# A change to a kernel

A Trainium2 kernel in Tile. Each change is traced through the code before it is run; then its result is given, and at the end why.

## The kernel

This version passes the check below. Parts that the changes do not touch are left out, as marked.

~~~python
import math
from contextlib import ExitStack
import concourse.bass as bass
import concourse.tile as tile
from concourse import mybir
from concourse.masks import make_identity
from concourse._compat import with_exitstack
F32 = mybir.dt.float32
I32 = mybir.dt.int32
BF16 = mybir.dt.bfloat16
AF = mybir.ActivationFunctionType
ALU = mybir.AluOpType
AX = mybir.AxisListType
PSUM = bass.MemoryType.PSUM
DRAM = bass.MemoryType.DRAM
P = 128
S = 32
T = 256
D = 256
RANK = 8
NKV, QPK, HD = 4, 4, 16
NE, FF = 8, 512
NTOK = S * T
NJ = NTOK // P
NSG = NJ // 4
CAP = int(math.ceil(NTOK * 2 / NE * 1.25))
BLK = 256
SURE = CAP // T
PACK = NJ // 4
NR = 3 * 4 * SURE
EARLYB = 11
NB = 2 * NTOK // BLK + NE - 1 + EARLYB - 8
PLANS = (54, 62, NB)
AHEAD = 20
HALF = 3.2
EARLY = 3
IDBASE = NTOK
DR = D + NE
X1, X2, RS, NM, WX = 0, DR, 2 * DR, 2 * DR + 1, 2 * DR + 2
NEG = -3.0e38
EPS = 1e-5
@with_exitstack
def block_kernel(ctx: ExitStack, tc: tile.TileContext, a: dict, out: bass.AP):
    nc = tc.nc
    const = ctx.enter_context(tc.tile_pool(name="const", bufs=1))
    dram = ctx.enter_context(tc.tile_pool(name="dram", bufs=1, space=DRAM))
    xx_d = dram.tile([T, S, WX], F32, name="xx_d")
    z2_d = dram.tile([NTOK, D], F32, name="z2_d")
    res_d = dram.tile([NSG, P, 4 * D], F32, name="res_d")
    y_d = dram.tile([2 * NTOK + P, D], F32, name="y_d")
    fac_d = dram.tile([S, RANK, 2 * D + NE], F32, name="fac_d")
    ident = const.tile([P, P], F32, name="ident")
    make_identity(nc, ident)
    neghalf = const.tile([P, 4], F32, name="neghalf")
    nc.vector.memset(neghalf, -0.5)
    ones_f = const.tile([P, P], F32, name="ones_f")
    nc.vector.memset(ones_f, 1.0)
    rwp = const.tile([P, 2, NE], F32, name="rwp")
    wp2 = const.tile([P, 2, DR], F32, name="wp2")
    rsum_wb = const.tile([P, 2, NE], F32, name="rsum_wb")
    def load(pool, name, shape, src, eng=None):
        t = pool.tile(shape, F32, name=name)
        (eng or nc.sync).dma_start(out=t, in_=src)
        return t
    def rstd_of(pool, mv, n, parts=P):
        ve = pool.tile([P, n], F32, name="ve")
        nc.gpsimd.tensor_scalar(ve[:parts], mv[:parts, :, 1], EPS, None, ALU.add)
        rs = pool.tile([P, n], F32, name="rs")
        nc.gpsimd.tensor_tensor(rs[:parts], ve[:parts], neghalf[:parts, :n], ALU.pow)
        return rs
    def stats(pool, mv, i, src, parts=P):
        st = pool.tile([P, nc.vector.BN_STATS_DIM], F32, name="st")
        nc.vector.bn_stats(st[:parts], src)
        nc.vector.bn_aggr(mv[:parts, i, :], st[:parts])
    xxp = ctx.enter_context(tc.tile_pool(name="xxp", bufs=EARLY))
    live2 = [{} for _ in range(NSG)]
    with ExitStack() as c1:
        k1 = c1.enter_context(tc.tile_pool(name="k1", bufs=1))
        w1 = c1.enter_context(tc.tile_pool(name="w1", bufs=2))
        pa = c1.enter_context(tc.tile_pool(name="pa", bufs=2, space=PSUM))
        live = [{} for _ in range(S)]
        def halves(name, src):
            return load(k1, name, [P, 2, src.shape[1]], src.rearrange("(c p) o -> p c o", p=P))
        def load_x(s, which=("xt", "xs")):
            v = live[s]
            if "xt" in which:
                v["xt"] = w1.tile([P, 2, T], F32, name="xt", bufs=4)
                nc.sync.dma_start(
                    out=v["xt"], in_=a["x_t"][s].rearrange("(c p) t -> p c t", p=P)
                )
            if "xs" in which:
                v["xs"] = w1.tile([P, 2, D], F32, name="xs", bufs=6)
                nc.sync.dma_start(
                    out=v["xs"], in_=a["x"][s].rearrange("(c p) d -> p c d", p=P)
                )
        head = c1.enter_context(ExitStack())
        head.enter_context(tc.manual_schedule())
        cond = load(k1, "cond", [S, D], a["cond"])
        w1t = halves("w1t", a["cond_w1t"])
        vec = load(k1, "vec", [P, 2, 5], a["vec"])
        w2t = halves("w2t", a["cond_w2t"])
        wq, wk = halves("wq", a["wq"]), halves("wk", a["wk"])
        load_x(0, "xt")
        c2w1 = halves("c2w1", a["c2_w1"])
        wv, wot = halves("wv", a["wv"]), halves("wot", a["wot"])
        c2mem = k1.tile([P, S // 2 * (2 * D + NE)], F32, name="c2mem")
        c2w2 = c2mem[:, : 4 * RANK * D].rearrange("p (f c o) -> p f c o", f=2, c=2)
        abt = c2mem.rearrange("p (n e) -> p n e", n=S // 2)
        fac = k1.tile([S, 2, RANK * D], F32, name="fac")
        def load_c2w2(f):
            nc.sync.dma_start(
                out=c2w2[:, f],
                in_=a["c2_w2"].rearrange("(c p) (f o) -> p f c o", p=P, f=2)[:, f],
            )
        load_c2w2(1)
        nc.sync.dma_start(
            out=fac.rearrange("s f o -> s (f o)"), in_=a["c2_b2"].to_broadcast([S, 2 * RANK * D])
        )
        load_x(0, "xs")
        load_x(1, "xt")
        rw = halves("rw", a["rw"])
        ln = load(const, "ln", [P, 2, 4], a["ln"])
        load_c2w2(0)
        load_x(1, "xs")
        load_x(2)
        base_t = halves("base_t", a["base_t"])
        base = k1.tile([P, 2, DR], F32, name="base")
        nc.sync.dma_start(
            out=base[:, :, :D], in_=a["base"].rearrange("(c p) o -> p c o", p=P)
        )
        for s in range(3, 5):
            load_x(s)
        nc.sync.dma_start(out=wp2[:, :, :D], in_=a["wp2"])
        wp2t = load(k1, "wp2t", [P, 2, 2, P], a["wp2t"].rearrange("(c p) g k -> p c g k", p=P))
        cb1, cb2, c2b1, lng, lnb = (vec[:, :, i] for i in range(5))
        gate1 = k1.tile([P, 2, S], F32, name="gate1")
        m_qk = k1.tile([P, 2, D], F32, name="m_qk")
        w_vo = k1.tile([P, 2, D], F32, name="w_vo")
        cmask = k1.tile([P, 3, P], F32, name="cmask")
        nc.gpsimd.memset(cmask, 0.0)
        for blk in (0, 2):
            nc.gpsimd.affine_select(
                out=cmask[:, blk, :], in_=cmask[:, blk, :], compare_op=ALU.is_ge,
                fill=NEG, base=0, pattern=[[-1, P]], channel_multiplier=1,
            )
        def dense(w, src):
            ps = pa.tile([P, 2, S], F32, name="ps_d", tag="b")
            for m in range(2):
                for c in range(2):
                    nc.tensor.matmul(
                        ps[:, m, :], lhsT=w[:, c, m * P : (m + 1) * P], rhs=src[:, c, :],
                        start=(c == 0), stop=(c == 1),
                    )
            return ps
        def turned(src):
            ps = pa.tile([P, 2, S], F32, name="ps_c", tag="d")
            for c in range(2):
                nc.tensor.transpose(ps[:, c, :], src[:, c * P : (c + 1) * P], ident[:S, :S])
            return ps
        def gates():
            cond_t = k1.tile([P, 2, S], F32, name="cond_t")
            nc.vector.tensor_copy(cond_t, turned(cond))
            ps = dense(w1t, cond_t)
            yield
            pre = k1.tile([P, 2, S], F32, name="pre")
            sg = k1.tile([P, 2, S], F32, name="sg")
            for c in range(2):
                nc.vector.tensor_scalar(
                    pre[:, c, :], ps[:, c, :], cb1[:, c : c + 1], None, ALU.add
                )
            nc.scalar.activation(sg, pre, AF.Sigmoid)
            hid = k1.tile([P, 2, S], F32, name="hid")
            nc.vector.tensor_tensor(hid, pre, sg, ALU.mult)
            yield
            ps = dense(w2t, hid)
            for c in range(2):
                nc.scalar.activation(
                    gate1[:, c, :], ps[:, c, :], AF.Sigmoid, bias=cb2[:, c : c + 1]
                )
            nc.vector.tensor_scalar(gate1, gate1, 1.0, None, ALU.add)
            yield
        def folded(dst, lhs, rhs, scale):
            ps = pa.tile([P, 2, D], F32, name="ps_w", tag="c")
            for m in range(2):
                for c in range(2):
                    nc.tensor.matmul(
                        ps[:, m, :], lhsT=lhs[:, c, m * P : (m + 1) * P], rhs=rhs[:, c, :],
                        start=(c == 0), stop=(c == 1),
                    )
            nc.vector.tensor_scalar(dst, ps, scale, None, ALU.mult)
        hg = k1.tile([P, 2, S], F32, name="hg")
        def condition():
            mv = k1.tile([P, 1, 2], F32, name="mv")
            stats(k1, mv, 0, cond, S)
            rs = rstd_of(k1, mv, 1, S)
            yield
            zc = k1.tile([S, D], F32, name="zc")
            nc.vector.tensor_scalar(
                zc, cond, mv[:S, 0, 0:1], rs[:S, 0:1], ALU.subtract, ALU.mult
            )
            ps = turned(zc)
            ae_t = k1.tile([P, 2, S], F32, name="ae_t")
            for c in range(2):
                nc.vector.tensor_scalar(
                    ae_t[:, c, :], ps[:, c, :], lng[:, c : c + 1], lnb[:, c : c + 1],
                    ALU.mult, ALU.add,
                )
            yield
            ps = dense(c2w1, ae_t)
            for c in range(2):
                nc.scalar.activation(hg[:, c, :], ps[:, c, :], AF.Gelu, bias=c2b1[:, c : c + 1])
            yield
        def factors(f, part):
            o = slice(512 * part, 512 * (part + 1))
            pf = pa.tile([P, 512], F32, name="ps_f", tag="d")
            for c in range(2):
                nc.tensor.matmul(
                    pf[:S], lhsT=hg[:, c, :], rhs=c2w2[:, f, c, o], start=(c == 0), stop=(c == 1)
# ... lines 219 to 226 left out
        rwb = k1.tile([P, 2, 2, NE], F32, name="rwb")
        def routed():
# ... lines 229 to 234 left out
            p_f = pa.tile([P, 2, RANK, S], F32, name="p_bt", tag="d")
# ... lines 236 to 239 left out
            bt = w1.tile([P, 2, S, RANK], F32, name="x1t")
# ... lines 241 to 243 left out
            p_r = pa.tile([P, S * RANK], F32, name="p_r", tag="d")
# ... lines 245 to 249 left out
            br = k1.tile([NE, S * RANK], F32, name="br")
            nc.vector.tensor_copy(br, p_r[:NE])
            yield
            p_t = pa.tile([P, 2, NE], F32, name="p_rt", tag="d")
# ... lines 254 to 257 left out
            brt = k1.tile([P, 2, NE], F32, name="brt")
# ... lines 259 to 263 left out
        def turned_factors(lo, hi):
            for e in range(2):
                for m in range(2):
                    q = 32 * (2 * e + m)
                    nc.sync.dma_start(
                        out=abt[q : q + RANK, lo:hi],
                        in_=fac_d.rearrange("(n e) r d -> e r n d", e=2)[e][:, lo:hi],
                    )
        def routed_base():
            p_b = pa.tile([P, 2, NE], F32, name="p_b", tag="d")
            for m in range(2):
                for c in range(2):
                    nc.tensor.matmul(
                        p_b[:, m, :], lhsT=base_t[:, c, m * P : (m + 1) * P], rhs=rwp[:, c, :],
                        start=(c == 0), stop=(c == 1),
                    )
            nc.vector.tensor_tensor(base[:, :, D:], p_b, rwp, ALU.add)
        def routed2(rwb):
            p_w = pa.tile([P, 2, NE], F32, name="p_w", tag="d")
# ... lines 283 to 289 left out
            p_c = pa.tile([P, 2, NE], F32, name="p_c", tag="d")
# ... lines 291 to 295 left out
        def scale_y(s):
            v = live[s]
            yt = v["yt"] = w1.tile([P, 2, T], F32, name="yt")
            for c in range(2):
                nc.scalar.activation(
                    yt[:, c, :], v["xt"][:, c, :], AF.Copy, scale=gate1[:, c, s : s + 1]
                )
        def project(s):
            project_z(s)
            project_v(s)
        def project_z(s):
            v = live[s]
            yt = v["yt"]
            p_z = pa.tile([P, 2, T], F32, name="p_z", tag="b")
            for m in range(2):
                for c in range(2):
                    nc.tensor.matmul(
                        p_z[:, m, :], lhsT=m_qk[:, c, m * P : (m + 1) * P], rhs=yt[:, c, :],
                        start=(c == 0), stop=(c == 1),
                    )
            zt = v["zt"] = w1.tile([P, 2, T], F32, name="zt")
            nc.vector.tensor_copy(zt, p_z)
        def project_v(s):
            v = live[s]
            yt = v["yt"]
            p_v = pa.tile([P, 2, D], F32, name="p_v", tag="c")
            for t in range(2):
                for c in range(2):
                    nc.tensor.matmul(
                        p_v[:, t, :], lhsT=yt[:, c, t * P : (t + 1) * P], rhs=w_vo[:, c, :],
                        start=(c == 0), stop=(c == 1),
                    )
            vs = v["vs"] = w1.tile([P, 2, D], F32, name="vs")
            nc.scalar.copy(vs, p_v)
        def layers(s):
            v = live[s]
            layer = v["layer"] = w1.tile([P, 2, DR], F32, name="layer")
            ps = [pa.tile([P, DR], F32, name=f"p_l{m}", tag="d") for m in range(2)]
            for m in range(2):
                q = slice(32 * (2 * (s % 2) + m), 32 * (2 * (s % 2) + m) + RANK)
                nc.tensor.matmul(
                    ps[m], lhsT=abt[q, s // 2, m * P : (m + 1) * P], rhs=abt[q, s // 2, D:],
                    start=True, stop=True,
                )
            for m in range(2):
                nc.vector.tensor_tensor(layer[:, m, :], ps[m], base[:, m, :], ALU.add)
        rows = []
        for i in range(3):
            t = k1.tile([P, 2, WX], F32, name=f"o12_{i}")
            nc.gpsimd.memset(t[:, :, D:DR], 0.0)
            rows.append(t)
        def softmax(s):
            v = live[s]
            yt, zt = v["yt"], v["zt"]
            p_s = pa.tile([P, 3, P], F32, name="p_s", tag="b")
# ... lines 351 to 360 left out
            sc = v["sc"] = w1.tile([P, 3, P], F32, name="sc")
            nc.vector.tensor_tensor(sc, p_s, cmask, ALU.add)
            nmax = w1.tile([P, 2], F32, name="nmax")
            nc.vector.tensor_reduce(nmax[:, 0:1], sc[:, 0, :], AX.X, ALU.max, negate=True)
            nc.vector.tensor_reduce(nmax[:, 1:2], sc[:, 1:3, :], AX.XY, ALU.max, negate=True)
            ssum = w1.tile([P, 2], F32, name="ssum")
# ... lines 367 to 371 left out
            rsum = v["rsum"] = w1.tile([P, 2], F32, name="rsum")
            nc.vector.reciprocal(rsum, ssum)
        def transpose_p(s):
            v = live[s]
            p_t = pa.tile([P, 3, P], F32, name="p_t", tag="a")
            for blk in range(3):
                nc.tensor.transpose(p_t[:, blk, :], v["sc"][:, blk, :], ident)
            pt = v["pt"] = w1.tile([P, 3, P], F32, name="pt")
            nc.scalar.copy(pt, p_t)
        def attend(s):
            v = live[s]
            pt, vs = v["pt"], v["vs"]
            p_o = pa.tile([P, 2, D], F32, name="p_o", tag="c")
# ... lines 385 to 396 left out
        def transpose_x1(s):
            v = live[s]
            p_y = pa.tile([P, 2, T], F32, name="p_y", tag="a")
            for c in range(2):
                for t in range(2):
                    nc.tensor.transpose(
                        p_y[:, c, t * P : (t + 1) * P], v["o12"][:, t, c * P : (c + 1) * P],
                        ident,
                    )
            x1t = v["x1t"] = w1.tile([P, 2, T], F32, name="x1t")
            nc.scalar.copy(x1t, p_y)
        def low_rank(s):
            v = live[s]
            o12 = v["o12"]
            mv = w1.tile([P, 2, 2], F32, name="mv1")
            for t in range(2):
                p_2 = pa.tile([P, DR], F32, name="p_2", tag="c")
                for c in range(2):
                    nc.tensor.matmul(
                        p_2, lhsT=v["x1t"][:, c, t * P : (t + 1) * P],
                        rhs=v["layer"][:, c, :], start=(c == 0), stop=(c == 1),
                    )
                nc.vector.tensor_tensor(o12[:, t, X2:RS], p_2, o12[:, t, :DR], ALU.add)
                stats(w1, mv, t, o12[:, t, X2 : X2 + D])
            ve = w1.tile([P, 2], F32, name="ve")
            nc.gpsimd.tensor_scalar(ve, mv[:, :, 1], EPS, None, ALU.add)
            nc.gpsimd.tensor_tensor(o12[:, :, RS], ve, neghalf[:, :2], ALU.pow)
            nc.vector.scalar_tensor_tensor(
                o12[:, :, NM], mv[:, :, 0], -1.0, o12[:, :, RS], ALU.mult, ALU.mult
            )
            nc.gpsimd.dma_start(
                out=xx_d[:, s, :].rearrange("(t p) e -> p t e", p=P), in_=o12
            )
        cst = head.enter_context(tc.tile_pool(name="cst", bufs=1))
        gate, hidden_c, router = gates(), condition(), routed()
        next(gate)
        next(hidden_c)
        next(gate)
        next(hidden_c)
        next(gate)
        scale_y(0)
        folded(m_qk, wq, wk, 1.0 / 16.0)
        next(hidden_c)
        project_z(0)
        folded(w_vo, wv, wot, 1.0)
        bothp = const.tile([P, 1 + NE * NJ], BF16, name="both")
        both = bothp[:, 1:].rearrange("p (e j) -> p e j", e=NE)
        nc.vector.memset(bothp[:, 0:1], 0.0)
        fresh = const.tile([P, NE, NJ], BF16, name="fresh")
        nc.vector.memset(fresh, 1.0)
        nc.vector.memset(fresh[:, :, 0], 0.0)
        scale_g = const.tile([P, NSG], F32, name="scale_g")
        nc.gpsimd.iota(
            scale_g, pattern=[[1, NSG]], base=1, channel_multiplier=0,
            allow_small_or_imprecise_dtypes=True,
        )
        nc.vector.reciprocal(scale_g, scale_g)
        rev = const.tile([P, NE], F32, name="rev")
        nc.gpsimd.iota(
            rev, pattern=[[-1, NE]], base=NE, channel_multiplier=0,
            allow_small_or_imprecise_dtypes=True,
        )
        softmax(0)
        project_v(0)
        scale_y(1)
        factors(1, 0)
        def bf(name, src):
            t = const.tile(src.shape, BF16, name=name)
            nc.vector.tensor_copy(t, src)
            return t
        same = cst.tile([P, 4, S], F32, name="same")
        lowb = cst.tile([P, 4, S], F32, name="lowb")
        nc.vector.memset(lowb, 0.0)
        for b in range(4):
            q = slice(32 * b, 32 * b + 32)
            nc.vector.tensor_copy(
                same[q], ident[q, q].unsqueeze(1).to_broadcast([S, 4, S])
            )
            if b < 3:
                nc.vector.tensor_copy(
                    lowb[q, b + 1 :, :], ident[q, q].unsqueeze(1).to_broadcast([S, 3 - b, S])
                )
        lows = cst.tile([P, 4, S], F32, name="lows")
        nc.gpsimd.memset(lows, 1.0)
        for b in range(4):
            q = slice(32 * b, 32 * b + 32)
            nc.gpsimd.affine_select(
                out=lows[q], in_=lows[q], compare_op=ALU.is_gt, fill=0.0, base=0,
                pattern=[[0, 4], [1, S]], channel_multiplier=-1,
            )
        ones = cst.tile([P, P], F32, name="ones")
        nc.vector.memset(ones, 1.0)
        lowp = cst.tile([P, P], F32, name="lowp")
        nc.gpsimd.affine_select(
            out=lowp, in_=ones, compare_op=ALU.is_gt, fill=0.0, base=0,
            pattern=[[1, P]], channel_multiplier=-1,
        )
        factors(1, 1)
        icolf = cst.tile([P, P], F32, name="icolf")
        nc.gpsimd.iota(
            icolf, pattern=[[1, P]], base=0, channel_multiplier=0,
            allow_small_or_imprecise_dtypes=True,
        )
        same = bf("same_b", same).rearrange("p b s -> p (b s)")
        lowb = bf("lowb_b", lowb).rearrange("p b s -> p (b s)")
        lows = bf("lows_b", lows).rearrange("p b s -> p (b s)")
        ones = bf("ones_b", ones)
        lowp = bf("lowp_b", lowp)
        irowf = cst.tile([P, 2 * NB], F32, name="irowf")
        nc.gpsimd.iota(
            irowf, pattern=[[1, 2 * NB]], base=0, channel_multiplier=0,
            allow_small_or_imprecise_dtypes=True,
        )
        icol = bf("icol_b", icolf.unsqueeze(2).to_broadcast([P, P, 8]))
        irow = bf("irow_b", irowf)
        factors(1, 2)
        freshg = const.tile([P, NE, NSG + 1], BF16, name="freshg")
        nc.vector.memset(freshg, 1.0)
        nc.vector.memset(freshg[:, :, 0], 0.0)
        freshg = freshg.rearrange("p e g -> p (e g)")
        freshc = const.tile([P, NE, PACK], BF16, name="freshc")
        nc.vector.memset(freshc, 1.0)
        nc.vector.memset(freshc[:, :, 0], 0.0)
        rowbits = const.tile([P, 2 * NJ], I32, name="rowbits")
        nc.gpsimd.iota(
            rowbits, pattern=[[P, NJ], [NTOK, 2]], base=IDBASE, channel_multiplier=1
        )
        nc.vector.tensor_scalar(rowbits, rowbits, 16, None, ALU.logical_shift_left)
        rb2 = const.tile([P, 2 * NJ, 2], BF16, name="rb2")
        nc.vector.tensor_copy(
            rb2, rowbits.bitcast(F32).unsqueeze(2).to_broadcast([P, 2 * NJ, 2])
        )
        factors(1, 3)
        project_z(1)
        transpose_p(0)
        attend(0)
        next(router)
        softmax(1)
        for i in range(2):
            factors(0, i)
        next(router)
        prow = const.tile([P, 1], F32, name="prow")
        nc.gpsimd.iota(
            prow, pattern=[[0, 1]], base=0, channel_multiplier=1,
            allow_small_or_imprecise_dtypes=True,
        )
        prow_s = const.tile([P, 1], F32, name="prow_s")
        nc.vector.tensor_scalar(prow_s, prow, float(BLK), None, ALU.mult)
        dump = const.tile([P, 1], F32, name="dump")
        nc.vector.tensor_scalar(dump, prow, float(IDBASE + 2 * NTOK), None, ALU.add)
        wqkv = load(const, "wqkv", [P, 2, 384], a["wqkv"].rearrange("(c p) m -> p c m", p=P))
        kmask = const.tile([P, 2, 2], F32, name="kmask")
        nc.vector.tensor_reduce(
            kmask.rearrange("p g b -> p b g"),
            ident.rearrange("p (h b g d) -> p b g h d", h=2, b=2, g=2), AX.XY, ALU.add,
        )
        nc.vector.tensor_scalar(kmask, kmask, 1.0 / math.sqrt(HD), None, ALU.mult)
        tmask = const.tile([P, 2, S], F32, name="tmask")
        nc.gpsimd.memset(tmask, 0.0)
        for i in range(2, 4):
            factors(0, i)
        next(router)
        turned_factors(0, 2)
        turned_factors(2, S // 2)
        rb2c = const.tile([P, 2 * PACK, 2], BF16, name="rb2c")
        for q in range(3):
            for b in range(4):
                r = SURE * (4 * q + b)
                nc.sync.dma_start(
                    out=rb2c[r : r + SURE],
                    in_=rb2[32 * b : 32 * b + SURE, 2 * PACK * q : 2 * PACK * (q + 1)],
                )
        project_v(1)
        scale_y(2)
        transpose_p(1)
        project_z(2)
        attend(1)
        vbd = []
        for i in range(5):
            vb = const.tile([P, NKV, 4, HD + 1], F32, name=f"vbd{i}")
            nc.vector.memset(vb, 0.0)
            vbd.append(vb)
        for b in range(4):
            q = slice(32 * b, 32 * b + 32)
            for vb in vbd:
                nc.vector.memset(vb[q, :, b, HD:], 1.0)
            nc.gpsimd.affine_select(
                out=tmask[q], in_=tmask[q], compare_op=ALU.is_ge, fill=NEG, base=0,
                pattern=[[0, 2], [-1, S]], channel_multiplier=1,
            )
        project_v(2)
        transpose_x1(0)
        routed_base()
        head.close()
        zeros = k1.tile([P, 2 * D], F32, name="zeros")
        nc.gpsimd.memset(zeros, 0.0)
        for s in range(2, S + 1):
            if s + 3 < S:
                load_x(s + 3)
            for n in range(3 * s - 12, min(3 * s - 9, NTOK // P)) if s > 3 else ():
                nc.sync.dma_start(
                    out=y_d[2 * P * n : 2 * P * (n + 1), :].rearrange("(p r) d -> p (r d)", r=2),
                    in_=zeros,
                )
            if s < S:
                softmax(s)
            if s == 3:
                routed2(rwb)
            if s == 29:
                for sg in range(EARLY):
                    xx = live2[sg]["xx"] = xxp.tile([P, 4, WX], F32, name="xx")
                    src = xx_d[16 * sg : 16 * sg + 16].rearrange("(j b) s e -> b s j e", j=4)
                    for b in range(4):
                        nc.sync.dma_start(
                            out=xx[32 * b : 32 * b + s - 1], in_=src[b, : s - 1]
                        )
            behind = [s - 1] if s > 3 else [1, 2] if s == 3 else [0]
            for e in behind:
                if s < 4:
                    layers(e)
                if e:
                    transpose_x1(e)
                if e == s - 1 and s < S - 1:
                    scale_y(s + 1)
                low_rank(e)
            if s >= 30:
                for sg in range(EARLY):
                    nc.sync.dma_start(
                        out=live2[sg]["xx"].rearrange("(b s) j e -> b s j e", b=4)[:, s - 2],
                        in_=xx_d[16 * sg : 16 * sg + 16, s - 2].rearrange(
                            "(j b) e -> b j e", b=4
                        ),
                    )
            if s == S:
                for sg in range(EARLY):
                    for b in range(4):
                        (nc.sync if b % 2 else nc.scalar).dma_start(
                            out=live2[sg]["xx"][32 * b + S - 1 : 32 * (b + 1)],
                            in_=rows[(S - 1) % 3][16 * sg + b : 16 * (sg + 1) : 4, 0, :],
                        )
            if s == 2:
                scale_y(3)
            if s < S:
                transpose_p(s)
            if s + 1 < S:
                project(s + 1)
            if 2 < s < S:
                layers(s)
            if s < S:
                attend(s)
    keep = ctx.enter_context(tc.tile_pool(name="keep", bufs=1))
    ln1w, ln1b, ln2w, ln2b = (ln[:, :, i] for i in range(4))
    wall = keep.tile([P, NE, 2, FF * 2], F32, name="wall")
    hot1 = keep.tile([P, NE, NJ], BF16, name="hot1")
    prob = keep.tile([P, NJ, 2], F32, name="prob")
    gap = keep.tile([P, NJ], F32, name="gap")
    at_row = keep.tile([P, 4, 2], F32, name="at_row")
    src_row = keep.tile([P, NB, 2], I32, name="src_row")
    dst_row = keep.tile([P, NB, 2], I32, name="dst_row")
    eids = [keep.tile([1, P], I32, name=f"eid{i}") for i in range(2)]
    plan = keep.tile([P, 1], I32, name="plan")
    logits = keep.tile([P, NJ, NE], F32, name="logits")
    hot1c = keep.tile([P, NE, PACK], BF16, name="hot1c")
    bothc = keep.tile([P, 2 + NE * PACK], BF16, name="bothc")
    in1 = keep.tile([P, NE, 3 * PACK], BF16, name="in1")
    other = keep.tile([P, NE, 3 * PACK], BF16, name="other")
    nc.gpsimd.memset(in1, 0.0)
    nc.gpsimd.memset(bothc[:, :2], 0.0)
    ep = ctx.enter_context(tc.tile_pool(name="ep", bufs=1))
    xts = [ep.tile([P, 2, BLK], F32, name=f"xt{i}") for i in range(2)]
    hts = [ep.tile([P, 4, BLK], F32, name=f"ht{i}") for i in range(2)]
    yss = [ep.tile([P, 2, D], F32, name=f"ys{i}") for i in range(2)]
    warm = ep.tile([P, 1], F32, name="warm")
    o2 = ctx.enter_context(tc.tile_pool(name="o2", bufs=2))
    eregs = [e.alloc_register("ereg") for e in (nc.scalar, nc.vector)]
    xgs, wcs = [], []
    def gather(n):
        for h in range(2):
            nc.gpsimd.indirect_dma_start(
                out=xgs[n % 4][:, h, :], out_offset=None,
                in_=z2_d[: 3 * PACK * P, :] if n < EARLYB else z2_d[:, :],
                in_offset=bass.IndirectOffsetOnAxis(ap=src_row[:, n, h : h + 1], axis=0),
            )
    def weights(n):
        eid, at_ = (eids[0], n) if n < EARLYB else (eids[1], n - EARLYB)
        i = int(n >= EARLYB)
        eng, copy = ((nc.scalar, nc.scalar.copy), (nc.vector, nc.vector.tensor_copy))[i]
        eng.load(eregs[i], eid[0:1, at_ : at_ + 1], bass_reorder=False)
        e = eng.snap(eregs[i], min_val=0, max_val=NE - 1)
        copy(
            wcs[n % 2].rearrange("p a f -> p (a f)"),
            wall[:, bass.ds(e, 1), :, :].rearrange("p e a f -> p (e a f)"),
        )
    def turn_in(n, ps):
        for c in range(2):
            for h in range(2):
                nc.tensor.transpose(
                    ps[:, c, h, :], xgs[n % 4][:, h, c * P : (c + 1) * P], ident
                )
        for c in range(2):
            nc.vector.tensor_scalar(
                xts[n % 2][:, c, :], ps[:, c].rearrange("p h s -> p (h s)"),
                ln2w[:, c : c + 1], ln2b[:, c : c + 1], ALU.mult, ALU.add,
            )
    def hidden(n, f2, ps):
        we1 = wcs[n % 2][:, 0].rearrange("p (c f) -> p c f", c=2)
        for i in range(2):
            f = 2 * f2 + i
            for c in range(2):
                nc.tensor.matmul(
                    ps[:, i, :], lhsT=we1[:, c, f * P : (f + 1) * P],
                    rhs=xts[n % 2][:, c, :], start=(c == 0), stop=(c == 1),
                )
        nc.scalar.activation(
            hts[n % 2][:, 2 * f2 : 2 * f2 + 2, :], ps, AF.Gelu_apprx_tanh
        )
    def result(n, ps):
        we2 = wcs[n % 2][:, 1].rearrange("p (c d) -> p c d", c=4)
        for h in range(2):
            for f in range(4):
                nc.tensor.matmul(
                    ps[:, h, :], lhsT=hts[n % 2][:, f, h * P : (h + 1) * P],
                    rhs=we2[:, f, :], start=(f == 0), stop=(f == 3),
                )
        nc.scalar.copy(yss[n % 2], ps)
        for h in range(2):
            nc.gpsimd.indirect_dma_start(
                out=y_d[:, :], in_=yss[n % 2][:, h, :], in_offset=None,
                out_offset=bass.IndirectOffsetOnAxis(ap=dst_row[:, n, h : h + 1], axis=0),
            )
    todo = []
    def advance(us):
        while todo and us > 0:
            cost = next(todo[0], "end")
            if cost == "end":
                todo.pop(0)
            elif cost is None:
                break
            else:
                us -= cost
    order = ctx.enter_context(ExitStack())
    order.enter_context(tc.manual_schedule())
    with ExitStack() as c2:
        w2 = c2.enter_context(tc.tile_pool(name="w2", bufs=2))
        pb = c2.enter_context(tc.tile_pool(name="pb", bufs=2, space=PSUM))
        tiles = [{} for _ in range(NJ)]
        def transposed(src, dst, c, w, b):
            ps = pb.tile([P, 4 * P], F32, name="ps_n", tag="a")
            for j in range(4):
                nc.tensor.transpose(
                    ps[:, j * P : (j + 1) * P], src[:, j, c * P : (c + 1) * P], ident
                )
            nc.scalar.activation(
                dst[:, c, :], ps, AF.Identity, bias=b[:, c : c + 1], scale=w[:, c : c + 1]
            )
        def fetch(sg):
            if sg < EARLY:
                return
            v = live2[sg]
            v["xx"] = (w2 if sg % 4 == EARLY else xxp).tile(
                [P, 4, WX], F32, name="xx", bufs=1 if sg % 4 == EARLY else EARLY
            )
            nc.sync.dma_start(
                out=v["xx"],
                in_=xx_d[16 * sg : 16 * sg + 16].rearrange("(j b) s e -> (b s) j e", j=4),
            )
        def normalise(sg, j):
            v = live2[sg]
            if j == 0:
                v["z"] = w2.tile([P, 4, D], F32, name="z")
            nc.scalar.activation(
                v["z"][:, j, :], v["xx"][:, j, X2 : X2 + D], AF.Identity,
                bias=v["xx"][:, j, NM : NM + 1], scale=v["xx"][:, j, RS : RS + 1],
            )
        def turn(sg, c):
            v = live2[sg]
            if c == 0:
                v["lnt"] = w2.tile([P, 2, 4 * P], F32, name="lnt")
            transposed(v["z"], v["lnt"], c, ln1w, ln1b)
        def project(n):
            v, j = tiles[n], n % 4
            ps = pb.tile([P, 384], F32, name="p_qkv", tag="q")
            for c in range(2):
                nc.tensor.matmul(
                    ps, lhsT=live2[n // 4]["lnt"][:, c, j * P : (j + 1) * P],
                    rhs=wqkv[:, c, :], start=(c == 0), stop=(c == 1),
                )
            qk = v["qk"] = w2.tile([P, 10, S], F32, name="qk", bufs=3)
# ... lines 785 to 791 left out
            kb = v["kb"] = w2.tile([P, 2, 4, S], F32, name="kb", bufs=3)
# ... lines 793 to 798 left out
        def scores(n):
            v = tiles[n]
            p_s = v["p_s"] = pb.tile([P, 2, 4 * P], F32, name="p_sc", tag="s", bufs=1)
            for gp in range(2):
                for h in range(2):
                    q = slice(64 * h, 64 * h + 64)
                    nc.tensor.matmul(
                        p_s[:, h, P * gp : P * (gp + 1)],
                        lhsT=v["qk"][q, 4 * gp : 4 * gp + 4, :].rearrange("p h s -> p (h s)"),
                        rhs=v["kb"][q, gp].rearrange("p n t -> p (n t)"), start=True, stop=True,
                    )
        def mask(n):
            v = tiles[n]
            p_s = v["p_s"]
            sc = v["sc"] = w2.tile([P, 16, S], F32, name="sc2", bufs=3)
# ... lines 814 to 820 left out
            mx = w2.tile([P, 16], F32, name="mx", bufs=3)
# ... lines 822 to 825 left out
        def turn_scores(n):
            v = tiles[n]
            ps = pb.tile([P, NKV, P], F32, name="ps_t", tag="a")
            for g in range(NKV):
                nc.tensor.transpose(
                    ps[:, g, :], v["sc"][:, 4 * g : 4 * g + 4, :].rearrange("p b t -> p (b t)"),
                    ident,
                )
            v["pt"] = w2.tile([P, NKV, P], F32, name="pt2")
            nc.scalar.activation(v["pt"], ps, AF.Exp)
        def values(n):
            v = tiles[n]
            p_a = pb.tile([P, 2, 4, 2, HD + 1], F32, name="p_av", tag="v", bufs=1)
# ... lines 839 to 844 left out
            rsm = w2.tile([P, 16], F32, name="rsm")
            nc.vector.reciprocal(rsm, pa16[:, :, HD])
            av = w2.tile([P, 16, HD], F32, name="av")
# ... lines 848 to 850 left out
            ao = v["ao"] = w2.tile([P, 2, P], F32, name="ao")
# ... lines 852 to 854 left out
        def output(n):
            v, j = live2[n // 4], n % 4
            xx = v["xx"]
            if j == 0:
                v["h1"] = o2.tile([P, 4, DR], F32, name="h1", bufs=3)
                v["mv2"] = o2.tile([P, 4, 2], F32, name="mv2")
                v["res"] = o2.tile([P, 4, D], F32, name="res", bufs=3)
                for w, o in ((a["moe_w1"], 0), (a["moe_w2"], 1)):
                    if n % 8 == 0:
                        c = 2 if o == 0 else 4
                        nc.sync.dma_start(
                            out=wall[:, n // 8, o, :].rearrange("p (c f) -> p c f", c=c),
# ... lines 867 to 869 left out
            p_p = pb.tile([P, DR], F32, name="p_pr", tag="p", bufs=1)
# ... lines 871 to 878 left out
        def normalise2(sg):
            v = live2[sg]
            rs2 = rstd_of(o2, v["mv2"], 4)
            nm2 = o2.tile([P, 4], F32, name="nm2")
            nc.gpsimd.tensor_tensor(nm2, v["mv2"][:, :, 0], rs2, ALU.mult)
            nc.gpsimd.tensor_scalar(nm2, nm2, -1.0, None, ALU.mult)
            v["rs2"], v["nm2"] = rs2, nm2
        def rows2(sg, j):
            v = live2[sg]
            nc.scalar.activation(
                v["h1"][:, j, :D], v["h1"][:, j, :D], AF.Identity, bias=v["nm2"][:, j : j + 1],
                scale=v["rs2"][:, j : j + 1],
            )
        def judge(sg):
# ... lines 893 to 896 left out
            of_mean = o2.tile(je, F32, name="of_mean")
# ... lines 898 to 908 left out
        def store(sg):
            v = live2[sg]
            nc.sync.dma_start(
                out=z2_d[4 * P * sg : 4 * P * (sg + 1), :].rearrange("(j p) d -> p j d", p=P),
                in_=v["h1"][:, :, :D],
            )
            nc.sync.dma_start(
                out=res_d[sg], in_=v["res"].rearrange("p j d -> p (j d)")
            )
        def route(first, n):
# ... lines 919 to 921 left out
            def tmp(name, shape):
                return o2.tile([P, 16] + shape, F32, name=name)[:, :n]
            def over_e(t):
                return t.unsqueeze(2).to_broadcast(je)
            revb = rev.unsqueeze(1).to_broadcast(je)
            hots = [
                hot1[:, :, js].rearrange("p e j -> p j e"),
                o2.tile([P, 16, NE], BF16, name="r_hot")[:, :n],
            ]
            left, val = lg, []
            cost = 0.22 if n > 8 else 0.19
            for k in range(2):
                vk = tmp(f"r_v{k}", [])
# ... lines 935 to 959 left out
        def at(i, first, f, *args):
            sg = (i - first) // 4
            if (i - first) % 4 == 0 and 0 <= sg < NSG:
                f(sg, *args)
        def by_expert(t):
            return t[:, : NE * PACK].rearrange("p (e j) -> p e j", e=NE)
        def packed(q):
            yield from route(PACK * q, PACK)
            for b in range(4):
                r = SURE * (4 * q + b)
                for t, u in ((both, by_expert(bothc[:, 2:])), (hot1, hot1c)):
                    nc.sync.dma_start(
                        out=u[r : r + SURE],
                        in_=t[32 * b : 32 * b + SURE, :, PACK * q : PACK * (q + 1)],
                    )
        def early():
            yield None
            mem = w2.tile([P, 4, D], F32, name="z").rearrange("p a b -> p (a b)")
            used = [0]
            def cut(n, dtype=F32):
                words = n if dtype is not BF16 else (n + 1) // 2
                t = mem[:, used[0] : used[0] + words]
                used[0] += words
                return (t if dtype is F32 else t.bitcast(dtype))[:, :n]
            ej = [NR, NE, PACK]
            def over_j(t):
                return t[:NR].unsqueeze(2).to_broadcast(ej)
# ... lines 987 to 995 left out
            ps = pb.tile([P, 4 * P], F32, name="ps_c", tag="a")
# ... lines 997 to 1016 left out
            nc.vector.tensor_tensor(off, upto, full, ALU.subtract)
            nc.vector.tensor_scalar(lim, upto, float(EARLYB * BLK), None, ALU.min)
            slot, has = cut(NE * PACK), cut(NE * PACK)
            nc.vector.tensor_tensor(
# ... lines 1021 to 1052 left out
            nc.vector.tensor_scalar(
                none[:NR], slots[:NR], 0.0, float(NB * BLK), ALU.is_equal, ALU.mult
            )
            yield 0.5
# ... lines 1057 to 1090 left out
            ps = pb.tile([P, 4 * P], F32, name="p_c2", tag="q")
# ... lines 1092 to 1099 left out
        def columns(out, col, n):
            k = col.shape[1] // 2
            dims = [col.shape[0], k, n // 2, 2]
            nc.vector.tensor_tensor(
                out.rearrange("p (k n h) -> p k n h", k=k, h=2),
                irow[: dims[0], :n].rearrange("p (n h) -> p n h", h=2).unsqueeze(1)
                .to_broadcast(dims),
                col.rearrange("p (k h) -> p k h", h=2).unsqueeze(2).to_broadcast(dims),
                ALU.is_equal,
            )
        def numbered(rows, bits):
            k = bits.shape[1]
            rows = rows.rearrange("p (k n h) -> p k n h", k=k, h=2)
            nc.vector.tensor_tensor(
                rows, rows, bits.unsqueeze(2).to_broadcast(rows.shape), ALU.mult
            )
# ... lines 1116 to 1129 left out
        def rows_of(table, tab, more, ns):
            nc.vector.tensor_scalar(tab, table.bitcast(I32), 16, None, ALU.logical_shift_right)
            nc.vector.tensor_scalar(
                src_row[:, ns, :].rearrange("p n h -> p (n h)"), tab, NTOK - 1, 0,
                ALU.bitwise_and, ALU.bitwise_or,
            )
            nc.vector.tensor_scalar(more, tab, 0.0, dump[:, 0:1], ALU.is_equal, ALU.mult)
            nc.vector.scalar_tensor_tensor(
                dst_row[:, ns, :].rearrange("p n h -> p (n h)"), tab, -float(IDBASE), more,
                ALU.add, ALU.add,
            )
        def experts_of(late, cnt, cnti, diag, i=0, ps=None):
# ... lines 1142 to 1148 left out
            if ps is None:
                ps = pb.tile([P, 4 * P], F32, name="p_eid", tag="a")
# ... lines 1151 to 1153 left out
        for i in range(-13, NJ + 1):
# ... lines 1155 to 1158 left out
            if i == NJ - 1:
                hidden(0, 0, pb.tile([P, 2, BLK], F32, name="ps_h", tag="q"))
# ... lines 1161 to 1168 left out
            if i == NJ - 2:
                turn_in(0, pb.tile([P, 2, 2, P], F32, name="ps_x0", tag="q"))
            if i == NJ - 1:
                hidden(0, 1, pb.tile([P, 2, BLK], F32, name="ps_h", tag="q"))
            advance(0.2 if i < 3 * PACK + 2 else 1.4)
            if 0 <= i - 1 < NJ:
                output(i - 1)
            if 0 <= i + 2 < NJ:
                scores(i + 2)
            if i == NJ - 4:
                while not begun:
                    advance(99)
                room = [xxp.tile([P, 4, WX], F32, name="xx") for _ in range(3)]
# ... lines 1182 to 1188 left out
            if NJ - 3 <= i < NJ:
                k = i - NJ + 3
                if k < 2:
                    gather(k + 1)
                    weights(k)
                else:
                    nc.gpsimd.tensor_tensor(other, both[:, :, : 3 * PACK], in1, ALU.subtract)
            for j in range(4):
# ... lines 1197 to 1220 left out
    pc = ctx.enter_context(tc.tile_pool(name="pc", bufs=1, space=PSUM))
    p_x = pc.tile([P, 2, 2, P], F32, name="ps_xt")
    p_hs = [pc.tile([P, 2, BLK], F32, name=f"ps_h{i}") for i in range(2)]
    p_ys = [pc.tile([P, 2, D], F32, name=f"ps_y{i}") for i in range(2)]
    with tc.tile_pool(name="rt", bufs=1) as rt, tc.tile_pool(
        name="rw", bufs=4
    ) as rwk, tc.tile_pool(name="rt_ps", bufs=1, space=PSUM) as rps:
        ej = [P, NE, NJ]
        flat = "p g e -> p (g e)"
        def t1(name, n=NSG, dtype=F32):
            return rt.tile([P, n, NE], dtype, name=name)
        def by_tile(t):
            return t.rearrange("p g e -> p e g").unsqueeze(3).to_broadcast([P, NE, NSG, 4])
        def over_j(t):
            return t.unsqueeze(3).to_broadcast([P, NE, NSG, 4])
        def earlier(name, src):
            t = rt.tile(ej, BF16, name=name)
            nc.vector.tensor_tensor_scan(
                t.rearrange("p e j -> p (e j)"), src[:, :-1],
                fresh.rearrange("p e j -> p (e j)"), 0.0, ALU.add, ALU.mult,
            )
            return t
        def rest():
            pre = earlier("pre", bothp)
            yield 1.2
            tot = rt.tile([P, NE], BF16, name="tot")
            nc.vector.tensor_tensor(tot, pre[:, :, NJ - 1], both[:, :, NJ - 1], ALU.add)
            keptp = rt.tile([P, 1 + NE * NJ], BF16, name="kept")
# ... lines 1249 to 1251 left out
            p_row = rps.tile(ej, F32, name="p_row", tag="long")
# ... lines 1253 to 1258 left out
            for js, t in ((slice(0, 3 * PACK), other), (slice(3 * PACK, NJ), both)):
                nc.vector.scalar_tensor_tensor(
                    kept[:, :, js], p_row[:, :, js], float(CAP),
                    t if t is other else t[:, :, js], ALU.is_lt, ALU.mult,
                )
            yield 0.75
# ... lines 1265 to 1267 left out
            p_run = rps.tile([P, NSG + 1, NE], F32, name="p_run", tag="small")
# ... lines 1269 to 1278 left out
            p_rank = rps.tile(ej, F32, name="p_rank")
# ... lines 1280 to 1306 left out
            cand = rt.tile([P, 1 + NE * (NSG + 1)], F32, name="cand")
# ... lines 1308 to 1313 left out
            last = rt.tile([P, NE, NSG + 1], F32, name="last")
# ... lines 1315 to 1318 left out
            jump = rt.tile([P, NE, NSG], F32, name="jump")
# ... lines 1320 to 1322 left out
            slot = rt.tile(ej, F32, name="slot")
# ... lines 1324 to 1344 left out
            slots = rt.tile([P, n2], F32, name="slots")
            slotk = slots.rearrange("p (j k) -> p j k", k=2)
            sums = rt.tile([P, NJ], F32, name="sums")
# ... lines 1348 to 1351 left out
            of_k = rt.tile(ej, F32, name="of_k")
# ... lines 1353 to 1359 left out
            none = rt.tile([P, n2], F32, name="none")
            nc.vector.tensor_scalar(
                none, slots, 0.0, float(NB * BLK), ALU.is_equal, ALU.mult
            )
            where = rt.tile([P, n2], I32, name="where")
            nc.vector.scalar_tensor_tensor(where, slots, -1.0, none, ALU.add, ALU.add)
            part = rt.tile([P, n2], BF16, name="part")
            col = rt.tile([P, 2 * n2], BF16, name="col")
            ints = [rt.tile([P, n2], I32, name=f"int{i}") for i in range(3)]
            split(*ints, part, col, where)
            yield 1.7
            late = rt.tile([P, NSG * NE], F32, name="late")
# ... lines 1372 to 1374 left out
            yield from experts_of(
                late, rt.tile([P, 1], F32, name="cnt"), rt.tile([P, 1], I32, name="cnti"),
                rt.tile([P, P], BF16, name="diag"), 1,
                rps.tile([P, P], F32, name="p_eid", tag="small"),
            )
            nbc = 2 * (NB - EARLYB)
            p_tab = rps.tile([P, nbc], F32, name="p_tab", tag="long")
            def passes(oh, wid, k):
                for i in range(8):
                    nc.tensor.matmul(
                        p_tab, lhsT=oh[:, :, i], rhs=wid[:, i, :],
                        start=(k == 0 and i == 0), stop=(k == n2 // 8 - 1 and i == 7),
                    )
            ready = []
            for g in range(0, n2 // 8 + 2, 2):
# ... lines 1390 to 1392 left out
                for k in range(g, min(g + 2, n2 // 8)):
                    oh = rwk.tile([P, P, 8], BF16, name="oh")
# ... lines 1395 to 1399 left out
                    wid = rwk.tile([P, 8, nbc], BF16, name="wid")
# ... lines 1401 to 1405 left out
            rows_of(
                p_tab, rt.tile([P, nbc], I32, name="tab"), rt.tile([P, nbc], F32, name="more"),
                slice(EARLYB, NB),
            )
            begun.append(True)
            yield 0.6
            over = rt.tile([P, NSG], F32, name="over")
# ... lines 1413 to 1416 left out
            most = rt.tile([P, 1], F32, name="most")
            nc.vector.tensor_reduce(most, over, AX.X, ALU.max)
            small = rt.tile([P, len(PLANS) - 1], F32, name="small")
            for i, n in enumerate(PLANS[:-1]):
                nc.vector.tensor_scalar(
                    small[:, i : i + 1], most, n - AHEAD + 0.01, None, ALU.is_gt
# ... lines 1423 to 1425 left out
            half = rt.tile([P, NJ], F32, name="half")
# ... lines 1427 to 1437 left out
        for n in range(AHEAD):
            if n:
                for f2 in range(2):
                    hidden(n, f2, p_hs[f2])
            else:
                at(65, 5, normalise2)
                at(66, 6, judge)
# ... lines 1445 to 1470 left out
    def experts(count, ready, w3, w3p):
# ... lines 1472 to 1474 left out
        if alone:
            assert ready[NSG - 2] <= last
            ready = [*ready[:-1], last]
            own = w3.tile([P, 2, 4, P], F32, name="own", bufs=1)
            pos = w3.tile([P, 2, P], F32, name="pos", bufs=1)
# ... lines 1480 to 1484 left out
        def mark(i):
            ms = []
            for k in range(2):
                m = w3.tile([P, 2, P], F32, name=f"mark{k}")
                nc.vector.tensor_scalar(
                    m, pos, at_row[:, i, k : k + 1], prob[:, end + i, k : k + 1],
                    ALU.is_equal, ALU.mult,
                )
                ms.append(m)
            nc.vector.tensor_tensor(ms[0], *ms, ALU.add)
            marks[i] = ms[0]
        def turn_marks(i):
            ps = w3p.tile([P, 2, P], F32, name="p_mark")
            for h in range(2):
                nc.tensor.transpose(ps[:, h, :], marks[i][:, h, :], ident)
            nc.scalar.copy(own[:, :, i, :], ps)
        def result_alone():
# ... lines 1502 to 1511 left out
            p_own = w3p.tile([P, 4, D], F32, name="p_own")
# ... lines 1513 to 1519 left out
        def fetch_rows(g):
            v = groups[g]
            y = v["y"] = w3.tile([P, 2, 4, D], F32, name="y")
            src = y_d[: 2 * NTOK].rearrange("(k g i j p) d -> k g i p j d", k=2, g=NSG, i=2, p=P)
            for i in range(2):
                for k in range(2):
                    nc.sync.dma_start(out=y[:, k, 2 * i : 2 * i + 2, :], in_=src[k, g, i])
            v["rs"] = w3.tile([P, 4, D], F32, name="rs")
            nc.sync.dma_start(out=v["rs"].rearrange("p j d -> p (j d)"), in_=res_d[g])
        def combine(g, i, p_own=None):
            v = groups[g]
            if i == 0:
                v["ot"] = w3.tile([P, 4, D], F32, name="ot")
            for k in range(2):
                nc.vector.scalar_tensor_tensor(
                    v["ot"][:, i, :], v["y"][:, k, i, :], prob[:, 4 * g + i, k : k + 1],
                    v["rs"][:, i, :] if k == 0 else v["ot"][:, i, :], ALU.mult, ALU.add,
                )
        def put(g, lo, hi, engs):
            for b in range(4):
                engs[b % len(engs)].dma_start(
                    out=out_v[b, :, 4 * g + lo : 4 * g + hi, :],
                    in_=groups[g]["ot"][32 * b : 32 * b + 32, lo:hi],
                )
        fetched, due = 0, []
        for n in range(AHEAD, count):
# ... lines 1546 to 1560 left out
            if alone and n == last:
                p_own = result_alone()
            else:
                result(n, p_ys[n % 2])
            while due and due[0][0] <= n:
# ... lines 1566 to 1585 left out
    def arm(count, ready):
        with tc.tile_pool(name="w3", bufs=2) as w3, ExitStack() as st:
            w3p = None
            if ready[NSG - 2] < count:
                w3p = st.enter_context(tc.tile_pool(name="w3p", bufs=1, space=PSUM))
            st.enter_context(tc.manual_schedule())
            experts(count, ready, w3, w3p)
    which = nc.values_load(plan[0:1, 0:1], min_val=0, max_val=len(PLANS) - 1)
    with ExitStack() as elses:
        for i, count in enumerate(PLANS):
            if i == len(PLANS) - 1:
                arm(count, [min(EARLYB + 4 * g + 11, NB) for g in range(NSG)])
            else:
                with tc.If(which == i) as cmp:
                    arm(count, [AHEAD + (count - AHEAD) * (g + 1) // NSG for g in range(NSG)])
# ... lines 1601 to 1603 left out
    def col(v):
        return v.reshape(2, P).T
# ... lines 1606 to 1628 left out
def kernel(**inputs):
# ... lines 1630 to 1634 left out
    for name, v in _layout({k: np.asarray(v) for k, v in inputs.items()}).items():
        v = np.ascontiguousarray(v)
        arrays[f"in_{name}_dram"] = v
        args[name] = nc.dram_tensor(
            f"in_{name}_dram", v.shape, mybir.dt.from_np(v.dtype), kind="ExternalInput"
        ).ap()
    out = nc.dram_tensor("out_0_dram", (S, T, D), F32, kind="ExternalOutput").ap()
# ... lines 1642 to 1646 left out
~~~

## The check

Each version is built for the chip and then run in the instruction-level simulator with its race detector on. The run must end, and the outputs must be finite and agree with the reference within bounds. A version can fail by a data race, a semaphore race, a deadlock, NaN or inf, wrong values, a read of memory that it has not written, or a refusal by the build. The simulator fills memory that was never written with NaN and refuses most reads of bytes that still belong to an earlier tile. Tile gives a tile its slot at its first write; tiles of one tag take their slots in the order in which the code first writes them, while other ready work may be reordered; a deadlock over slots is found when the kernel is built.

## Change 1, to the kernel above

~~~diff
--- before.py
+++ after.py
@@ -593,7 +593,7 @@
         for s in range(2, S + 1):
             if s + 3 < S:
                 load_x(s + 3)
-            for n in range(3 * s - 12, min(3 * s - 9, NTOK // P)) if s > 3 else ():
+            for n in range(3 * s - 12, min(3 * s - 9, NTOK // P)) if s > 99 else ():
                 nc.sync.dma_start(
                     out=y_d[2 * P * n : 2 * P * (n + 1), :].rearrange("(p r) d -> p (r d)", r=2),
                     in_=zeros,
~~~

### Trace

1. The diff has one hunk. The condition on the inner loop goes from `s > 3` to `s > 99`. Under it stands one `nc.sync.dma_start` with `out=y_d[2 * P * n : 2 * P * (n + 1), :]...` and `in_=zeros`. It touches DRAM `y_d` [16512, 256], SBUF tile `zeros` [128, 512] in pool `k1`, and the sync queue. No shape, tag or PSUM bank changes.

2. Loop by hand. `s` runs over `range(2, 33)`, so 32 is the largest value and `s > 99` is never true.
   - Before, s=4: n = 0, 1, 2, rows 0 to 767.
   - Before, s=14: n = 30, 31, 32.
   - Before, s=24: n = 60, 61, 62. s=25: `range(63, min(66, 64))` gives n = 63, rows 16128 to 16383. s=26: `range(66, 64)` is empty.
   - In all, 64 transfers of 256 rows cover 16384 = 2·NTOK rows, each once. After, there are none.

3. Does the removal leave a wait or a tile without its partner? `zeros` is still made and filled by `nc.gpsimd.memset(zeros, 0.0)`, now with no reader, and its release follows that memset alone. No semaphore is written by hand here; waits come from recorded accesses, so the waits tied to the removed transfers vanish with them. The scatters lose their write-after-write partner, which removes a hazard. SBUF use is the same. No deadlock or space fault arises.

4. Who else writes `y_d`? The printed writer is in `result(n, ps)`: `out=y_d[:, :], in_=yss[n % 2][:, h, :]` with `out_offset` from `dst_row[:, n, h : h + 1]`. Each scatter carries 128 rows. `result_alone` is partly left out, but its name `p_own` [P, 4, D] points to a PSUM result rather than a table fill, and nothing rests on that.

5. Where do unused slots scatter? `rows_of` sets `more` to `(tab == 0) * dump`, with `dump = prow + IDBASE + 2 * NTOK`, then `dst_row = tab - IDBASE + more`. An empty slot gets 2·NTOK + p, that is rows 16384 to 16511. A used slot carries its own identity, `rowbits` = IDBASE + token + NTOK·k, and lands in row token + NTOK·k. So a row below 16384 is written only if that (token, choice) pair holds a slot. Empty slots never fill the gaps.

6. Who reads the rows? `fetch_rows(g)` takes `src = y_d[: 2 * NTOK]` and loads `src[k, g, i]` for k = 0, 1 and i = 0, 1, which is every row of group g: g=0 reads tokens 0 to 511 of both choices, g=8 tokens 4096 to 4607, and g=15 tokens 7680 to 8191. No mask is applied to this read. The last group may be shortened in an `alone` arm; the others are read whole.

7. Does every pair hold a slot? `kept` is formed with `p_row[:, :, js], float(CAP), ..., ALU.is_lt, ALU.mult`, so a pair whose rank within its expert reaches CAP = ceil(8192·2/8·1.25) = 2560 is dropped. A balanced expert has 2048 pairs, so one expert more than 25% above the mean drops some. In `rest`, `none` sends a slot value of 0 to NB·BLK, outside the table, so a dropped pair gets no table entry.

8. Do drops occur with these inputs? The inputs are not printed. `PLANS = (54, 62, NB)` is telling: 54 blocks hold 54·256 = 13824 pairs and 62 hold 15872, both under 16384. Without drops at least 64 blocks are needed, so the two shorter arms could serve no input at all. Their presence, and the choice of `which` at run time, indicate routing in which well over 500 pairs are dropped.

9. What does an unwritten row do? It holds the simulator's NaN. `fetch_rows` copies it into `y`, and `combine` computes `y * prob + rs` with `ALU.mult, ALU.add`. Even if the left-out lines make `prob` zero for a dropped pair, NaN times 0 is NaN; the former 0.0 row gave 0. `ot` becomes NaN and `put` sends it to the output.

10. Could an order fault come first? The remaining `y_d` accesses are scatters and later reads of the same DRAM tile, ordered through its recorded accesses; the hunk adds no access. The Trainium skill's DMA page asks for unique indices within a scatter. The dump rows use the partition number, unique in one transfer, and are never read.

11. Weighing: removal of the zero fill is harmless to ordering, space and slots. The fault is the set of rows of dropped pairs, read with no writer. Given drops, it holds on every schedule, and the poison appears as NaN in `combine` and the output. Doubt remains between the label for NaN and that for an unwritten read, and over an input set without drops. Forecast: NaN.

Verdict before the run: it produces NaN or inf (chance of passing: 6 in 100).

### Result

The version produced NaN or inf.

~~~text
NonfiniteError: y_d_63 has 25088 nan elements, 38.28125%
~~~

## Why change 1 failed

Another version passed the same check. Against the failing version:

~~~diff
--- before.py
+++ after.py
@@ -30,7 +30,7 @@
 NR = 3 * 4 * SURE
 EARLYB = 11
 NB = 2 * NTOK // BLK + NE - 1 + EARLYB - 8
-PLANS = (54, 62, NB)
+PLANS = (50, 52, NB)
 AHEAD = 20
 HALF = 3.2
 EARLY = 3
@@ -593,7 +593,7 @@
         for s in range(2, S + 1):
             if s + 3 < S:
                 load_x(s + 3)
-            for n in range(3 * s - 12, min(3 * s - 9, NTOK // P)) if s > 99 else ():
+            for n in range(3 * s - 12, min(3 * s - 9, NTOK // P)) if s > 3 else ():
                 nc.sync.dma_start(
                     out=y_d[2 * P * n : 2 * P * (n + 1), :].rearrange("(p r) d -> p (r d)", r=2),
                     in_=zeros,
~~~

With `s > 99` over `range(2, S + 1)` (largest `s` is 32), none of the 64 transfers that put `zeros` into rows 0 to 16383 of `y_d` is issued. The only other printed writer is the scatter in `result`, whose rows come from `dst_row`. Empty slots go to row 2·NTOK + p, and a pair dropped by `p_row < CAP` gets no slot, so its row is never written.

`fetch_rows` reads every row without a mask. Each of its DMAs from `src[k, g, i]` covers 128·2·256 = 65536 elements. The message's 25088 elements are 38.28125% of exactly that, and 25088 / 256 = 98 whole rows out of 256. So the likely reporting access is one of these loads; the message names `y_d_63` but no instruction or group.

The deciding rule is the check's: never-written memory is NaN. The repair restores `s > 3`, so the rows of dropped pairs hold 0.0 again. The passing version also has `PLANS = (50, 52, NB)`, but that is not what cures the fault: the kernel before change 1 has `PLANS = (54, 62, NB)` and `s > 3`, and it passes too. This is a cure, since the readers rely on those rows.

On a chip the DRAM would hold undetermined bytes. If `prob` is zero for a dropped pair, finite leftovers vanish and only NaN or inf bits do harm; otherwise any leftover corrupts the output. The lines that settle `prob` are left out, so harm on a chip is open and not run.

The trace in hindsight. The forecast was right, and the cause is the real one. Steps 5 to 7 decided it: scatters write only pairs that hold a slot, while `fetch_rows` reads all rows.

Step 7, "`none` sends a slot value of 0 to NB·BLK, outside the table": `where` also adds -1.0, giving 74·256 − 1 = 18943. That is the last of the positions 0 to 18943 that 74 blocks of 256 hold, but the table in `rest` has only `nbc = 2 * (NB - EARLYB)` = 126 columns, for the 63 blocks of `slice(EARLYB, NB)`, so the value still lies outside the table.

Step 8, "well over 500 pairs are dropped": 16384 − 15872 gives at least 512 for the 62-block arm, no more. The step inferred drops from `PLANS`, a guess; the 98 missing rows now confirm unfilled rows.

Steps 9 and 11, where the NaN passes through `combine` to the output ("the poison appears as NaN in `combine` and the output"): the message names `y_d`, with the element count of a `fetch_rows` load, before `combine`.

The doubt about inputs without drops is settled. Whether `prob` is zero for dropped pairs stays open.

To carry over. When a change removes a fill of a DRAM table that is later scattered by index and read whole, check whether the scatter reaches every row read, counting entries dropped by a capacity limit. A zero weight does not protect a read of NaN.
